# A change to a kernel

A Trainium2 kernel in raw Bass. Each change is traced through the code before it is run; then its result is given, and at the end why.

## The inputs

From the reference program:

~~~python
kernel_name = 'mk_gnn_resnorm_d2_gnn_r8_b1e5bc'
~~~

The reference program's inputs, by name, type and shape:

~~~text
x: float32 [6250, 128]
src: int32 [106250]
dst: int32 [106250]
edge_attr_64: float32 [106250, 64]
edge_weight: float32 [106250]
L0_gnn_w1: float32 [128, 128]
L0_gnn_w2: float32 [128, 128]
L0_gnn_a: float32 [1, 128]
L1_gnn_We1: float32 [64, 128]
L1_gnn_be1: float32 [128]
L1_gnn_We2: float32 [128, 128]
L1_gnn_be2: float32 [128]
L1_gnn_Wt: float32 [1, 128]
L1_gnn_bt: float32 [128]
L1_gnn_Wn1: float32 [256, 128]
L1_gnn_bn1: float32 [128]
L1_gnn_Wn2: float32 [128, 128]
L1_gnn_bn2: float32 [128]
~~~

## The kernel

This version passes the check below. Parts that the changes do not touch are left out, as marked.

~~~python
from contextlib import ExitStack
import concourse.bass as bass
from concourse import mybir
ALU = mybir.AluOpType
ACT = mybir.ActivationFunctionType
F32 = mybir.dt.float32
BF16 = mybir.dt.bfloat16
I32 = mybir.dt.int32
AX = mybir.AxisListType
P = 128
C = 128
NODES = 6250
EDGES = 106250
# ... lines 14 to 16 left out
EC = 64
NB = -(-NODES // P)
NCH = 7
NC = NB // NCH
QE = 512
NQ = -(-EDGES // QE)
QK = (P, NQ - P)
QF = QK[1] // 16 * 16 - 16
TAIL = EDGES - (NQ - 1) * QE
GQ, GT = 3, 12
NG = -(-NQ // GQ)
RG = 4
LASTQ = NQ - (NG - 1) * GQ
W = 64
NP = 6400
# ... lines 32 to 34 left out
QR = 32 // HEADS
NO_NODE = 30000
BIG = float(2 ** 100)
EPS = 1e-5
NT = -(-EDGES // P)
# ... lines 40 to 50 stand in the diff
assert NCH * NC == NB and NQ % RB == 0 and 16 <= QF < QK[1] <= P
def is_int(v):
    return isinstance(v, int)
def need(eng, sem, value):
    if is_int(value) and value <= 0:
        return
    eng.wait_ge(sem, value)
def build(nc, x, src, dst, attr, ew, w1, w2, a, We1, be1, We2, be2, Wt, bt, Wn1, bn1, Wn2, bn2,
          hi_d, y_d, x1_d, rel_d, scan_d, max_d, sum_d, agg_d, out):
    with ExitStack() as ctx:
        def sb(name, shape, dt=F32):
            return ctx.enter_context(nc.sbuf_tensor(name, shape, dt))
        def sem(name):
            return ctx.enter_context(nc.semaphore(name))
        T = sb("T", [P, 2 * NB, 3, C], BF16)
        acc = sb("acc", [P, 2, NP])
        G = sb("G", [P, RG, GT * C])
        Dbc = sb("Dbc", [P, RG, GT * P], BF16)
        ohT = sb("ohT", [P, GQ, QE], BF16)
        oh = sb("oh", [P, GT * W])
        msg = sb("msg", [P, GT * C])
        V = sb("V", [P, GQ, QE])
# ... lines 73 to 83 left out
        IDX = sb("IDX", [P, NQ * 4], I32)
        idx = sb("idx", [P, RG, GT], I32)
        baseR = sb("baseR", [1, NQ], I32)
# ... lines 87 to 112 left out
        TF = T[:, :, :, :].rearrange("p b k c -> p (b k c)").bitcast(F32)
# ... lines 114 to 129 left out
        back = oh[0:16, P:2 * P]
# ... lines 131 to 144 left out
        Dc, same, apart = V[:, 0, 0:P], V[:, 0, P:2 * P], V[:, 0, 2 * P:3 * P]
        xRT, u3, uM, atT = V[:, 1, 0:P], V[:, 1, P:2 * P], V[:, 1, 2 * P:3 * P], V[0:EC, 1, 3 * P:4 * P]
# ... lines 147 to 149 left out
        hR, at0, ew0 = R1[:, :], R2[:, 0:EC], R3[:, :]
        mOld, mTile, mNew, less = (XM[:, i * HEADS:(i + 1) * HEADS] for i in range(4))
        ones, baseF = R4[0:1, :], oh[0:1, 0:NQ]
        X1 = TF[:, 0:NB * C].rearrange("p (b c) -> p b c", b=NB)
        T2 = TF[:, NB * C:3 * NB * C]
        CW = NCH * C
        def chunk_buffers(at):
            return [T2[:, (at + i) * CW:(at + i + 1) * CW].rearrange("p (b c) -> p b c", b=NCH) for i in range(2)]
        xc = chunk_buffers(0)
        xs = chunk_buffers(2)
# ... lines 160 to 168 stand in the diff
        efS = G[:, 0, QE:2 * QE]
        zS = G[:, 1, 0:QE]
        hS = G[:, 1, QE:2 * QE]
        ohB = G[:, 2, 0:4 * W]
# ... lines 173 to 180 stand in the diff
        s_w2 = sem("second_weights_loaded")
        s_col = sem("columns_loaded")
        s_x = [sem(f"x_loaded_{c}") for c in range(NC)]
        s_fill = sem("fills_done")
# ... lines 185 to 210 left out
        s_g = [[sem(f"rows_gathered_{i}_{j}") for j in range(GQ)] for i in range(RG)]
        s_db = [sem(f"block_destinations_loaded_{i}") for i in range(RG)]
        s_ds = [sem(f"scan_destinations_loaded_{i}") for i in range(RG)]
# ... lines 214 to 234 left out
        s_agg = sem("aggregates_ready")
        s_acc = sem("aggregates_added")
        s_m = {n: sem("mid_" + n) for n in ("gT", "dmax", "rd", "gat", "xs", "st", "mv", "ve", "sd", "rs", "nm",
                                            "x1", "xT", "xTc", "y", "ys", "cl")}
# ... lines 239 to 246 stand in the diff
        s_x2 = sem("shares_added")
        s_f = {n: sem("last_" + n) for n in ("copy", "nr", "o", "xs", "st", "mv", "ve", "sd", "rs", "nm", "x1")}
        s_out = [sem(f"output_written_{i}") for i in range(2)]
        s_flag = sem("edges_judged")
        s_odd_q = sem("oddities_found")
        s_odd_s = sem("oddities_summed")
        s_pre = {"ones": s_oh, "base": s_exs, "dst": s_db[0], "rows": s_db[1], "fill": s_db[2], "tables": s_ds[0]}
        s_1 = {"turn": s_g[0][0], "idx": s_ds[1], "rows": s_g[0][1], "dc": s_g[0][2], "xt": s_g[1][0],
               "dt": s_g[1][1], "xc": s_g[1][2], "u": s_u, "v": s_v, "e": s_lk, "log": s_log, "lc": s_lc,
               "apart": s_mask, "lb": s_ohT, "lt": s_lt, "lm": s_r1, "tm": s_r2, "new": s_r3,
               "stored": s_g[2][0]}
# ... lines 258 to 268 stand in the diff
               "y": s_m["y"], "ys": s_m["ys"], "stored": s_yw[0], "back": s_yw[1]}
        s_passed = {n: sem("waits_passed_" + n) for n in ("sp", "pool", "pe", "dve", "act")}
        ctx.enter_context(nc.allow_non_contiguous_dma(reason="a few hundred words in all"))
        block = ctx.enter_context(nc.Block())
        def unit_of(unit, part, blocks):
            flat = T[:, :, :, :].rearrange("p b k c -> p b (k c)")
            if is_int(unit):
                return flat[:, 2 * UB * unit:2 * UB * unit + 2 * blocks:2, part * C:(part + 1) * C]
            return flat[:, bass.ds(2 * UB * unit, blocks, 2), part * C:(part + 1) * C]
        def passed(eng, name):
            eng.sem_inc(s_passed[name], 1)
        def quads(g):
            return LASTQ if is_int(g) and g == NG - 1 else GQ
        def run_steps(eng, step, lag=MLAG):
            for g in range(RG):
                step(g, g % RG, g // RG, None)
            turns = (NG - 1 - RG) // RG - 1
            with eng.Fori(0, lag - 1) as k:
                for i in range(RG):
                    step(RG * k + RG + i, i, k + 1, None)
            with eng.Fori(lag - 1, turns) as k:
                for i in range(RG):
                    step(RG * k + RG + i, i, k + 1, k + 1 - lag)
            for g in range(RG + RG * turns, NG + 2):
                step(g, g % RG, g // RG, g // RG - lag)
        def stage(g, lag):
            if is_int(g):
                return g - lag if 0 <= g - lag < NG else None
            return g - lag
        def later(q, lag):
            if is_int(q):
                return q - lag if 0 <= q - lag < NQ else None
            return q - lag
        def slot(r, k, lag):
# ... lines 303 to 318 stand in the diff
            for c in range(NC):
                b1 = min((c + 1) * NCH, FB)
                sp.dma_start(xN[:, c * NCH:b1, :],
                             x[c * NCH * P:b1 * P, :].rearrange("(b p) c -> p b c", p=P)).then_inc(s_x[c], 16)
            sp.wait_ge(s_fill, 6)
            sp.dma_start(xN[0:NODES - FB * P, FB, :], x[FB * P:NODES, :]).then_inc(s_x[NC - 1], 16)
            for u in range(NU + 1):
                b1 = min((u + 1) * UB, NB)
                sp.wait_ge(s_hic, u + 1)
                sp.dma_start(hi_d[u * UB * P:b1 * P, :].rearrange("(b p) c -> p b c", p=P),
                             hiS[:, u * UB:b1, :]).then_inc(s_hw, 16)
# ... lines 330 to 332 left out
            sp.dma_start(scan_d[H0 + NQ * QE:H0 + NQ * QE + 16 * P].rearrange("(p e) -> p e", e=P),
                         back).then_inc(s_sw, 16)
            for k, rows in enumerate(QK):
                at = k * P * QE
                sp.dma_start(scan_d[H0 + at:H0 + at + rows * QE].rearrange("(p e) -> p e", e=QE),
                             DS[0:rows, k, :]).then_inc(s_sw, 16)
                sp.dma_start(rel_d[at:at + rows * QE].rearrange("(p e) -> p e", e=QE),
                             D128[0:rows, k, :]).then_inc(s_sw, 16)
            for b0, b1, units in ((0, 4 * UB, 4), (4 * UB, 8 * UB, 8), (8 * UB, NB, NU + 1)):
                sp.wait_ge(s_h3, units)
                sp.dma_start(T[0:W, 2 * b0 + 1:2 * b1:2, :, :], T[W:P, 2 * b0:2 * b1:2, :, :]).then_inc(s_odd, 16)
                first = max(b0 - 1, 0)
                sp.dma_start(T[W:P, 2 * first + 1:2 * b1 - 1:2, :, :],
                             T[0:W, 2 * first + 2:2 * b1:2, :, :]).then_inc(s_odd, 16)
            sp.wait_ge(s_sw, 16 * 6)
            sp.wait_ge(s_flag, 1)
            with sp.If(sp.value_load(unusual[0:1, 0:1], min_val=0, max_val=1) > 0):
# ... lines 350 to 355 left out
                sp.wait_ge(s_2["turn"], NT + 1)
                with sp.Fori(0, NB) as b:
                    sp.wait_ge(s_2["back"], b + 1)
                    passed(sp, "sp")
                    sp.dma_start(oldR, sum_d[bass.ds(b * P, P), :]).then_inc(s_2["loaded"], 16)
                sp.wait_ge(s_2["back"], NB + 1)
                def load_x(c):
# ... lines 363 to 366 left out
                    if b1 < (c + 1) * NCH:
                        sp.dma_start(xc[c % 2][0:NODES - FB * P, NCH - 1, :], x[FB * P:NODES, :]).then_inc(s_mx[c % 2], 16)
# ... lines 369 to 372 left out
                for c in range(NC):
                    load_x(c + 2)
                    sp.wait_ge(s_m["ys"], c + 1)
                    sp.dma_start(y_d[c * CW:(c + 1) * CW, :].rearrange("(b p) c -> p b c", p=P),
                                 yS[c % 2]).then_inc(s_yw[c % 2], 16)
            with sp.Else():
                def step(g, s, n, m):
                    f = stage(g, 0)
                    if f is not None:
                        need(sp, s_ohT, GQ * (f - RG + 1))
                        cnt = quads(f) * QE
                        sp.dma_start(Dbc[:, s, 0:cnt],
                                     rel_d[bass.ds(f * (GQ * QE), cnt)].rearrange("(o e) -> o e", o=1)
                                     .to_broadcast([P, cnt])).then_inc(s_db[s], 16)
# ... lines 387 to 413 left out
                def store_rows(m):
                    sp.wait_ge(s_n["ys"], m + 1)
                    passed(sp, "sp")
                    sp.dma_start(rows_of(y_d, m), mYb).then_inc(s_n["stored"], 16)
# ... lines 418 to 420 left out
                b0 = MC * MB * P
# ... lines 422 to 424 left out
                sp.dma_start(xE[0:NODES - FB * P, MN - 1, :], x[FB * P:NODES, :]).then_inc(s_n["x"], 16)
                sp.wait_ge(s_u, NQ)
                sp.wait_ge(s_n["kept"], 16 * MC)
                sp.dma_start(X1[:, 0:MC * MB, :], x1_d.rearrange("(b p) c -> p b c", p=P)).then_inc(s_n["back"], 16)
                sp.wait_ge(s_n["ys"], MC + 1)
                sp.dma_start(y_d[b0:NB * P, :].rearrange("(b p) c -> p b c", p=P), yE).then_inc(s_n["stored"], 16)
                sp.wait_ge(s_acc, 2 * NQ)
            with sp.If(sp.value_load(unusual[0:1, 0:1], min_val=0, max_val=1) > 0):
                sp.wait_ge(s_m["cl"], 1)
                sp.dma_start(agg_d.rearrange("(p b) c -> p (b c)", p=P), accH[:, 0:NB * C]
                             ).then_inc(s_3["table"], 16)
                def load_tile(t, n):
                    sp.wait_ge(s_3["turn"], t + 1)
                    passed(sp, "sp")
                    sp.dma_start(at0[0:n, :], attr[bass.ds(t * P, n), :]).then_inc(s_3["at"], 16)
                    sp.dma_start(ew0[:, 0:n], ew[bass.ds(t * P, n)].rearrange("(o e) -> o e", o=1)
                                 .to_broadcast([P, n])).then_inc(s_3["ew"], 16)
# ... lines 442 to 444 left out
                sp.wait_ge(s_3["turn"], NT + 1)
                with sp.Fori(0, NB) as b:
                    sp.wait_ge(s_3["back"], b + 1)
                    passed(sp, "sp")
                    sp.dma_start(oldR[:, 0:C], agg_d[bass.ds(b * P, P), :]).then_inc(s_3["loaded"], 16)
                for c in range(NC):
                    sp.wait_ge(s_f["x1"], c + 1)
                    b1 = min((c + 1) * NCH, FB)
                    sp.dma_start(out[c * CW:b1 * P, :].rearrange("(b p) c -> p b c", p=P),
                                 yS[c % 2][:, 0:b1 - c * NCH, :]).then_inc(s_out[c % 2], 16)
                last = yS[(NC - 1) % 2]
                sp.dma_start(out[FB * P:NODES, :], last[0:NODES - FB * P, NCH - 1, :]).then_inc(s_out[(NC - 1) % 2], 16)
                sp.wait_ge(s_out[0], 16 * ((NC + 1) // 2 + NC % 2))
                sp.wait_ge(s_out[1], 16 * (NC // 2 + 1 - NC % 2))
            with sp.Else():
                def load(q, r, last=False):
                    need(sp, s_b["at"], q - RB + 1)
                    need(sp, s_b["tw"], q - RB + 1)
                    if not last:
# ... lines 464 to 470 stand in the diff
                    sp.wait_ge(s_b["cl"], 1)
                    sp.dma_start(atB[:, r, 0:full * EC].rearrange("p (t c) -> p t c", c=EC),
                                 attr[e0:e0 + full * P, :].rearrange("(t p) c -> p t c", p=P)).then_inc(s_at[r], 16)
# ... lines 474 to 502 stand in the diff
        def _(pool):
            pool.memset(ident[:, :], 0.0).then_inc(s_c2, 1)
            pool.memset(down[:, :], 0.0).then_inc(s_c2, 1)
            pool.memset(up[:, :], 0.0).then_inc(s_c2, 1)
# ... lines 507 to 518 left out
            pool.dma_start(baseR[:, :], dst[0:(NQ - 1) * QE + 1:QE].rearrange("(p q) -> p q", p=1)).then_inc(s_row, 16)
# ... lines 520 to 527 left out
            pool.dma_start(bn1B[:, :], bn1.rearrange("(o c) -> o c", o=1).to_broadcast([P, C])).then_inc(s_col, 16)
            pool.dma_start(bn2B[:, :], bn2.rearrange("(o c) -> o c", o=1).to_broadcast([P, C])).then_inc(s_col, 16)
            pool.wait_ge(s_flag, 1)
            pool.wait_ge(s_hw, 16 * (NU + 1))
            with pool.If(pool.value_load(unusual[0:1, 0:1], min_val=0, max_val=1) > 0):
                def gathered(row, table, k, done):
                    pool.indirect_dma_start(out=row, out_offset=None, in_=table,
                                            in_offset=bass.IndirectOffsetOnAxis(ap=idx[:, 0, k:k + 1], axis=0)
                                            ).then_inc(done, 16)
                def scattered(row, table, done):
                    pool.indirect_dma_start(out=table, out_offset=bass.IndirectOffsetOnAxis(ap=idx[:, 0, 1:2], axis=0),
                                            in_=row, in_offset=None).then_inc(done, 16)
                pool.wait_ge(s_pre["tables"], 32)
                pool.wait_ge(s_pre["rows"], 1)
                pool.sem_inc(s_1["turn"], 1)
                with pool.Fori(0, NT) as t:
                    pool.wait_ge(s_1["idx"], t + 1)
# ... lines 545 to 548 left out
                    pool.wait_ge(s_1["new"], t + 1)
                    passed(pool, "pool")
                    scattered(mNew, max_d[:, :], s_1["stored"])
                    pool.wait_ge(s_1["stored"], 16 * (t + 1))
                    pool.sem_inc(s_1["turn"], 1)
                pool.sem_inc(s_2["turn"], 1)
                with pool.Fori(0, NT) as t:
                    pool.wait_ge(s_2["idx"], t + 1)
# ... lines 557 to 560 left out
                    pool.wait_ge(s_2["new"], t + 1)
                    passed(pool, "pool")
                    scattered(newR, sum_d[:, :], s_2["stored"])
                    pool.wait_ge(s_2["stored"], 16 * (t + 1))
                    pool.sem_inc(s_2["turn"], 1)
            with pool.Else():
                def step(g, s, n, m):
# ... lines 568 to 573 left out
                    for t in range(quads(f) * 4):
                        pool.indirect_dma_start(
                            out=G[:, s, t * C:(t + 1) * C], out_offset=None, in_=hi_d[:, :],
                            in_offset=bass.IndirectOffsetOnAxis(ap=idx[:, s, t:t + 1], axis=0)).then_inc(s_g[s][t // 4], 16)
                run_steps(pool, step)
            with pool.If(pool.value_load(unusual[0:1, 0:1], min_val=0, max_val=1) > 0):
                def gathered(row, table, k):
                    pool.indirect_dma_start(out=row, out_offset=None, in_=table,
                                            in_offset=bass.IndirectOffsetOnAxis(ap=idx[:, 0, k:k + 1], axis=0)
                                            ).then_inc(s_3["rows"], 16)
                pool.wait_ge(s_yw[0], 16 * ((NC + 1) // 2))
                pool.wait_ge(s_yw[1], 16 * (NC // 2))
                pool.wait_ge(s_3["table"], 16)
                pool.sem_inc(s_3["turn"], 1)
                with pool.Fori(0, NT) as t:
                    pool.wait_ge(s_3["idx"], t + 1)
# ... lines 590 to 592 left out
                    pool.wait_ge(s_3["new"], t + 1)
                    passed(pool, "pool")
                    pool.indirect_dma_start(out=agg_d[:, :], out_offset=bass.IndirectOffsetOnAxis(ap=idx[:, 0, 1:2], axis=0),
                                            in_=newR[:, 0:C], in_offset=None).then_inc(s_3["stored"], 16)
                    pool.wait_ge(s_3["stored"], 16 * (t + 1))
                    pool.sem_inc(s_3["turn"], 1)
            with pool.Else():
                def gather_y(q, r):
                    pool.wait_ge(s_b["idx"], q + 1)
                    need(pool, s_b["zs"], q - RB + 1)
                    passed(pool, "pool")
# ... lines 604 to 610 stand in the diff
                with pool.Fori(0, NQ // RB - 1) as k:
                    for r in range(RB):
                        gather_y(k * RB + RB + r, r)
        HJ = ps[0:4]
        HI = ps[4:4 + HR]
        def units_after(c):
            return range(max(c - 1, 0) * NCH // UB, (c * NCH // UB if c < NC else NU + 1))
# ... lines 618 to 621 left out
        def _(act):
# ... lines 623 to 638 left out
            def keep_hi(u):
                b0, b1 = u * UB, min((u + 1) * UB, NB)
                act.wait_ge(s_hp, u + 1)
                act.activation(hiS[:, b0:b1, :].rearrange("p b c -> p (b c)"), HI[u % HR][:, 0:(b1 - b0) * C],
                               ACT.Copy).then_inc(s_hic, 1)
            for c in range(NC + 1):
                if c < NC:
                    act.wait_ge(s_xt, c + 1)
                    for i, w_ in ((0, 4), (1, 3)):
                        act.activation(xT[:, c * CW + i * 512:c * CW + i * 512 + w_ * P],
                                       ps[2 * (c % 2) + i][:, 0:w_ * P], ACT.Copy).then_inc(s_xtc, 1)
                for u in units_after(c):
                    keep_hi(u)
            def stage_idx(f, s):
                cnt = quads(f) * 4
                act.activation(idx[:, s, 0:cnt], IDX[:, bass.ds(f * GT, cnt)], ACT.Copy).then_inc(s_idx, 1)
# ... lines 655 to 657 left out
            def second_part(unit, r, blocks=UB):
                act.wait_ge(s_hr, unit + 1)
                act.activation(unit_of(unit, 1, blocks), hjr[:, r, 0:blocks, :], ACT.Copy).then_inc(s_h2, 1)
            def first_part(unit, r, blocks=UB):
                act.wait_ge(s_hh, unit + 1)
                act.activation(unit_of(unit, 0, blocks), HJ[r][:, 0:blocks * C].rearrange("p (b c) -> p b c", b=blocks),
                               ACT.Copy).then_inc(s_h1, 1)
# ... lines 665 to 668 left out
            act.wait_ge(s_hw, 16 * (NU + 1))
# ... lines 670 to 686 left out
            with act.If(act.value_load(unusual[0:1, 0:1], min_val=0, max_val=1) > 0):
# ... lines 688 to 691 left out
                with act.Fori(0, NT) as t:
                    act.wait_ge(s_1["turn"], t + 1)
                    stage_rows(t, (IDX, DSTi, DSTx), s_1["idx"])
                    act.wait_ge(s_1["xt"], t + 1)
                    act.activation(xRT, ps[0][:, 0:P], ACT.Copy).then_inc(s_1["xc"], 1)
                    act.wait_ge(s_1["u"], t + 1)
                    act.activation(u3, ps[2][:, 0:P], ACT.Copy, scale=0.3).then_inc(s_1["v"], 1)
                    act.wait_ge(s_1["log"], t + 1)
                    act.activation(LG[:, bass.ds(t * HEADS, HEADS)], ps[3][:, 0:HEADS], ACT.Copy).then_inc(s_1["lc"], 1)
                with act.Fori(0, NT) as t:
                    act.wait_ge(s_2["turn"], t + 1)
# ... lines 703 to 705 left out
                for c in range(NC + 1):
                    if c >= 1:
                        act.wait_ge(s_m["xT"], c)
                        need(act, s_m["y"], c - 1)
                        act.activation(x1T[:, 0:512], ps[2][:, :], ACT.Copy).then_inc(s_m["xTc"], 1)
                        act.activation(x1T[:, 512:CW], ps[3][:, 0:CW - 512], ACT.Copy).then_inc(s_m["xTc"], 1)
# ... lines 712 to 714 left out
            with act.Else():
                def step(g, s, n, m):
                    f, b, p = stage(g, 0), stage(g, 1), stage(g, 2)
                    nq = quads(f) if f is not None else 0
                    def scaled(j):
# ... lines 720 to 723 left out
                        act.activation(V[:, j, :], U[j][:, :], ACT.Copy, scale=0.3).then_inc(s_v, 1)
                    nodes = m is not None and (not is_int(m) or m < MC)
                    if nodes and s == 0:
# ... lines 727 to 732 left out
                        act.activation(mD[:, :], accD[:, cut], ACT.Copy).then_inc(s_n["copy"], 1)
                    scaled(0)
                    if nodes and s == 1:
                        act.wait_ge(s_n["copy"], m + 1)
                        passed(act, "act")
                        act.activation(accH[:, bass.ds(m * (MB * P), MB * P)], AwP[:, 0:1].to_broadcast([P, MB * P]),
                                       ACT.Copy).then_inc(s_n["zero"], 1)
                    if p is not None:
                        act.wait_ge(s_ext, p + 1)
                        need(act, s_agg, GQ * p)
                        act.activation(EXs[:, :, 1:DC],
                                       EXp[:, HALO * HEADS:(HALO + GT) * HEADS].rearrange("p (t h) -> p t h", h=HEADS),
                                       ACT.Copy).then_inc(s_exs, 1)
                    scaled(1)
                    if nodes and s == 2:
                        act.wait_ge(s_n["xT"], m + 1)
                        act.activation(mT[:, :], AG[1][:, 0:MB * P], ACT.Copy).then_inc(s_n["xTc"], 1)
# ... lines 750 to 758 left out
                act.activation(V[:, 1, :], ps[1][:, :], ACT.Copy).then_inc(s_n["xTc"], 1)
            with act.If(act.value_load(unusual[0:1, 0:1], min_val=0, max_val=1) > 0):
                with act.Fori(0, NT) as t:
                    act.wait_ge(s_3["turn"], t + 1)
                    act.activation(idx[:, 0, 0:1], IDX[:, bass.ds(t, 1)], ACT.Copy)
                    act.activation(idx[:, 0, 1:2], DSTi[:, bass.ds(t, 1)], ACT.Copy).then_inc(s_3["idx"], 1)
                    act.wait_ge(s_3["h1"], t + 1)
                    act.activation(r1T, ps[2][:, 0:P], ACT.Relu, bias=cols[:, 1:2]).then_inc(s_3["r1"], 1)
                    act.wait_ge(s_3["ew"], 16 * (t + 1))
                    act.activation(twT, ew0, ACT.Sigmoid, bias=cols[:, 4:5], scale=cols[:, 3:4]).then_inc(s_3["tw"], 1)
                    act.wait_ge(s_3["zs"], t + 1)
                    act.activation(hR, zR, ACT.Relu).then_inc(s_3["h"], 1)
                for c in range(NC):
                    deviation(c, s_f)
                    need(act, s_out[c % 2], 16 * (c // 2))
# ... lines 774 to 787 stand in the diff
                    if z is not None:
                        act.wait_ge(s_b["zs"], z + 1)
                        need(act, s_b["agg"], z)
                        act.activation(hS, zS, ACT.Relu).then_inc(s_b["h"], 1)
                        if not is_int(z) or z + RB < NQ:
                            stage_b(z + RB, (r - 3) % RB)
                    if h is not None:
# ... lines 795 to 802 stand in the diff
        @block.vector
        def _(dve):
            steps = [0]
            def settled(ins):
                steps[0] += 1
                ins.then_inc(s_own, 1)
                dve.wait_ge(s_own, steps[0])
# ... lines 810 to 817 left out
            dve.memset(back, -BIG).then_inc(s_fill, 1)
# ... lines 819 to 834 left out
            last = msg[:, 2 * QE:2 * QE + 2].unsqueeze(2)
# ... lines 836 to 839 left out
            settled(dve.tensor_tensor(equal, D4[:, :, 0:QE:P], D4[:, :, P - 1:QE:P], ALU.is_equal))
            dve.scalar_tensor_tensor(out=odd[:, 3:5].unsqueeze(2), in0=D4[:, :, QE - 1:QE], scalar=float(NO_NODE),
                                     in1=last, op0=ALU.is_lt, op1=ALU.mult)
            settled(dve.scalar_tensor_tensor(out=odd[:, 5:13].rearrange("p (k t) -> p k t", k=2),
# ... lines 844 to 847 left out
            settled(dve.tensor_scalar(B64i[:, :], D4i[:, :, 0], -W, None, ALU.bitwise_and))
            settled(dve.tensor_copy(B64[:, :], B64i[:, :]))
            for k in range(2):
                ins = dve.tensor_scalar(D128[:, k, :], D4[:, k, :], B64[:, k:k + 1], None, ALU.subtract)
            ins.then_inc(s_p, 1)
            dve.wait_ge(s_odd_s, 1)
            dve.wait_ge(s_row, 16)
            late = small[0:1, 24:26]
# ... lines 856 to 862 stand in the diff
            settled(dve.tensor_scalar(first[:, 0:MC], iotaF[0:1, 0:MC], float(MB * P), float(MB * P), ALU.mult, ALU.add))
            settled(dve.tensor_tensor(ahead[:, 0:MC], first[:, 0:MC],
                                      baseR[0:1, q0:q0 + (MC - 1) * GQ * RG + 1:GQ * RG], ALU.is_gt))
            settled(dve.tensor_reduce(late[:, 0:1], ahead[:, 0:MC], AX.X, ALU.add))
            settled(dve.tensor_tensor(late[:, 1:2], late[:, 1:2], late[:, 0:1], ALU.add))
            dve.tensor_scalar(unusual[:, :], late[:, 1:2], 1.0, None, ALU.min).then_inc(s_flag, 1)
            for i in range(4):
                lst, k = i // 2, i % 2
                to = (IDX, R64)[lst][:, k * P * 4:(k * P + QK[k]) * 4].rearrange("p (q j) -> p j q", j=4)
# ... lines 872 to 876 left out
            settled(dve.tensor_scalar(tabR[:, :], baseR[:, :], -W, None, ALU.bitwise_and))
# ... lines 878 to 899 left out
            dve.wait_ge(s_h3, NU + 1)
            dve.wait_ge(s_hh, NU + 1)
            def moments(c, S):
                dve.wait_ge(S["xs"], c + 1)
# ... lines 904 to 937 left out
            dve.memset(acc[:, 0, :], 0.0).then_inc(s_zero, 1)
            dve.wait_ge(s_flag, 1)
            with dve.If(dve.value_load(unusual[0:1, 0:1], min_val=0, max_val=1) > 0):
                dve.memset(acc[:, 1, :], 0.0).then_inc(s_zero, 1)
                dve.memset(ones, 1.0).then_inc(s_pre["ones"], 1)
                dve.tensor_copy(baseF, baseR[:, :]).then_inc(s_pre["base"], 1)
# ... lines 944 to 951 left out
                dve.tensor_copy(DSTi, DSTf).then_inc(s_pre["rows"], 1)
                def spread_destination(t, S):
                    dve.wait_ge(S["turn"], t + 1)
                    dve.tensor_copy(Dc, DSTf[:, bass.ds(t, 1)].to_broadcast([P, P])).then_inc(S["dc"], 1)
                    dve.wait_ge(S["dc"], t + 1)
# ... lines 957 to 977 left out
                    dve.tensor_tensor(mNew, mTile, mOld, ALU.max).then_inc(s_1["new"], 1)
                with dve.Fori(0, NT) as t:
                    spread_destination(t, s_2)
                    dve.tensor_scalar(same, ps[1][:, 0:P], Dc[:, 0:1], None, ALU.is_equal).then_inc(s_2["same"], 1)
# ... lines 982 to 989 left out
                    dve.tensor_tensor(newR, ps[0][:, 0:C + DC], oldR, ALU.add).then_inc(s_2["new"], 1)
                dve.wait_ge(s_2["turn"], NT + 1)
                dve.sem_inc(s_2["back"], 1)
# ... lines 993 to 995 left out
                    dve.tensor_copy(accD[:, bass.ds(b * P, P)], ps[1][0:DC, 0:P]).then_inc(s_2["back"], 1)
# ... lines 997 to 1018 left out
                        dve.tensor_tensor(xs[c % 2], xs[c % 2], xc[c % 2], ALU.add).then_inc(s_m["xs"], 1)
# ... lines 1020 to 1030 left out
            with dve.Else():
# ... lines 1032 to 1139 left out
                    dve.tensor_tensor(flat, flat, att[:, 0:n * C], ALU.add).then_inc(s_n["xs"], 1)
# ... lines 1141 to 1170 left out
                dve.wait_ge(s_n["back"], 16)
                dve.wait_ge(s_n["x1"], MC + 1)
            def add_shares(b):
                dve.tensor_scalar(share, bn2B[:, :], count[:, bass.ds(b, 1)], None,
                                  ALU.mult).then_inc(s_share, 1)
                dve.wait_ge(s_share, b + 1)
                row = X1[:, bass.ds(b, 1), :].rearrange("p b c -> p (b c)")
                dve.scalar_tensor_tensor(out=row, in0=row, scalar=2.0, in1=share, op0=ALU.mult,
                                         op1=ALU.add).then_inc(s_x2, 1)
            with dve.If(dve.value_load(unusual[0:1, 0:1], min_val=0, max_val=1) > 0):
                dve.memset(accH, 0.0).then_inc(s_m["cl"], 1)
                dve.wait_ge(s_m["cl"], 1)
                with dve.Fori(0, NT) as t:
                    spread_destination(t, s_3)
                    dve.tensor_scalar(same, ps[1][:, 0:P], Dc[:, 0:1], None, ALU.is_equal).then_inc(s_3["same"], 1)
                    dve.wait_ge(s_3["t"], t + 1)
                    dve.tensor_copy(atT, ps[0][0:EC, 0:P]).then_inc(s_3["tc"], 1)
# ... lines 1188 to 1192 left out
                    dve.wait_ge(s_3["rows"], 32 * (t + 1))
                    dve.tensor_tensor(zR, ps[4][:, 0:C], hiT, ALU.add).then_inc(s_3["zs"], 1)
                    dve.wait_ge(s_3["sum"], t + 1)
                    dve.tensor_tensor(newR[:, 0:C], ps[5][:, 0:C], oldR[:, 0:C], ALU.add).then_inc(s_3["new"], 1)
# ... lines 1197 to 1199 left out
                dve.wait_ge(s_3["turn"], NT + 1)
                dve.sem_inc(s_3["back"], 1)
                with dve.Fori(0, NB) as b:
                    dve.wait_ge(s_3["bt"], b + 1)
                    dve.tensor_copy(accH[:, bass.ds(b * P, P)], ps[0][:, 0:P]).then_inc(s_3["back"], 1)
                for c in range(NC):
# ... lines 1206 to 1212 left out
                    ins.then_inc(s_f["xs"], 1)
                    moments(c, s_f)
                    factors(c, s_f)
            with dve.Else():
                def finish(m, n, o, x1, xf, yf):
                    dve.wait_ge(s_f["o"], m + 1)
                    dve.tensor_tensor(xf, x1, o, ALU.add).then_inc(s_f["xs"], 1)
                    dve.wait_ge(s_f["xs"], m + 1)
# ... lines 1221 to 1238 left out
                def edge(q, r, k, m):
                    g4, z, e = later(q, 4), later(q, 3), later(q, 2)
                    t = later(q, 0)
                    if g4 is not None:
                        dve.wait_ge(s_b["agg"], g4 + 1)
                        need(dve, s_b["acc"], g4)
                        base = dve.value_load(baseR[0:1, bass.ds(g4, 1)], min_val=0, max_val=NODES - 1)
                        w_ = accH[:, bass.ds(base, W)]
                        dve.tensor_tensor(w_, ps[4][:, 0:W], w_, ALU.add).then_inc(s_b["acc"], 1)
                    if z is not None:
                        rr, kk = slot(r, k, 3)
                        dve.wait_ge(s_gy[rr], 64 * (kk + 1))
                        dve.wait_ge(s_b["z"], z + 1)
                        need(dve, s_b["h"], z)
                        dve.tensor_tensor(zS, ps[3][:, :], Yb[:, rr, :], ALU.add).then_inc(s_b["zs"], 1)
                        need(dve, s_b["agg"], z)
                        dve.tensor_tensor(ohB.rearrange("p (t n) -> p t n", n=W),
                                          iotaF[:, :].unsqueeze(1).to_broadcast([P, 4, W]),
                                          R64[:, bass.ds(z * 4, 4)].unsqueeze(2).to_broadcast([P, 4, W]),
                                          ALU.is_equal).then_inc(s_b["oh"], 1)
                    if e is not None:
                        dve.wait_ge(s_b["ef"], e + 1)
                        dve.wait_ge(s_b["tw"], e + 1)
                        need(dve, s_b["z"], e)
                        dve.scalar_tensor_tensor(out=efS, in0=ps[2][:, :], scalar=cols[:, 2:3], in1=twS,
                                                 op0=ALU.add, op1=ALU.mult).then_inc(s_b["efs"], 1)
                    if t is not None:
# ... lines 1266 to 1287 stand in the diff
                normalise(LOOPED, rest, xr, yr)
        @block.tensor
        def _(pe):
            pe.wait_ge(s_c, 4)
            def project(unit, banks, turns, half, copied, done):
                need(pe, copied, unit - turns + 1)
                for b in range(unit * UB, min((unit + 1) * UB, NB)):
                    c0 = b % UB * C
# ... lines 1296 to 1304 left out
            for c in range(NC + 1):
# ... lines 1306 to 1312 left out
                for u in units_after(c):
                    if u == 0:
                        pe.wait_ge(s_w, 16)
                    pe.wait_ge(s_xtc, 2 * ((min((u + 1) * UB, NB) - 1) // NCH + 1))
# ... lines 1317 to 1331 left out
            pe.wait_ge(s_hr, NU + 1)
            def bank(first, i):
                return ps[first + i // 4][:, (i % 4) * P:(i % 4 + 1) * P]
            with pe.If(pe.value_load(unusual[0:1, 0:1], min_val=0, max_val=1) > 0):
# ... lines 1336 to 1338 left out
                def turn_destination(t, S):
                    pe.wait_ge(S["dc"], t + 1)
                    passed(pe, "pe")
                    pe.transpose(ps[1][:, 0:P], Dc, ident[:, :]).then_inc(S["dt"], 1)
                with pe.Fori(0, NT) as t:
                    turn_destination(t, s_1)
                    pe.wait_ge(s_1["rows"], 48 * (t + 1))
# ... lines 1346 to 1361 left out
                with pe.Fori(0, NT) as t:
                    turn_destination(t, s_2)
                    pe.wait_ge(s_2["same"], t + 1)
                    pe.wait_ge(s_2["r"], t + 1)
                    passed(pe, "pe")
                    pe.matmul(ps[0][:, 0:C + DC], same, R, start=True, stop=True).then_inc(s_2["sum"], 1)
                with pe.Fori(0, NB) as b:
                    pe.wait_ge(s_2["loaded"], 16 * (b + 1))
# ... lines 1370 to 1373 left out
                pe.wait_ge(s_2["back"], NB + 1)
# ... lines 1375 to 1394 left out
            with pe.Else():
                def step(g, s, n, m):
# ... lines 1397 to 1427 left out
                    def logit(of, at, j, i):
                        t = 4 * j + i
                        tile = E[:, j, i * P:(i + 1) * P]
                        first = is_int(of) and of == 0
# ... lines 1432 to 1499 left out
                    if nodes and s != 1:
                        pe.wait_ge(s_n[("xs", None, "xTc", "ys")[s]], m + 1)
# ... lines 1502 to 1524 left out
            with pe.If(pe.value_load(unusual[0:1, 0:1], min_val=0, max_val=1) > 0):
                with pe.Fori(0, NT) as t:
                    turn_destination(t, s_3)
                    pe.wait_ge(s_3["at"], 16 * (t + 1))
                    passed(pe, "pe")
                    pe.transpose(ps[0][0:EC, 0:P], at0, ident[:, :]).then_inc(s_3["t"], 1)
# ... lines 1531 to 1539 left out
                    pe.wait_ge(s_3["same"], t + 1)
                    pe.wait_ge(s_3["h"], t + 1)
                    passed(pe, "pe")
                    pe.matmul(ps[5][:, 0:C], same, hR, start=True, stop=True).then_inc(s_3["sum"], 1)
                with pe.Fori(0, NB) as b:
                    pe.wait_ge(s_3["loaded"], 16 * (b + 1))
                    passed(pe, "pe")
                    pe.transpose(ps[0][:, 0:P], oldR[:, 0:C], ident[:, :]).then_inc(s_3["bt"], 1)
                pe.wait_ge(s_3["back"], NB + 1)
# ... lines 1549 to 1554 left out
            with pe.Else():
                def edge(q, r, k, m):
                    g4, z, e, h, t = (later(q, lag) for lag in (4, 3, 2, 1, 0))
                    if g4 is not None:
                        pe.wait_ge(s_b["h"], g4 + 1)
                        pe.wait_ge(s_b["oh"], g4 + 1)
                        need(pe, s_b["acc"], g4)
                        for i in range(4):
                            ins = pe.matmul(ps[4][:, 0:W], hS[:, i * C:(i + 1) * C], ohB[:, i * W:(i + 1) * W],
                                            start=(i == 0), stop=(i == 3))
                        ins.then_inc(s_b["agg"], 1)
                    if z is not None:
                        pe.wait_ge(s_b["efs"], z + 1)
                        need(pe, s_b["zs"], z)
                        for i in range(4):
                            ins = pe.matmul(ps[3][:, i * C:(i + 1) * C], efS[:, i * P:(i + 1) * P], wN1[:, 1, :],
                                            start=True, stop=True)
                        ins.then_inc(s_b["z"], 1)
                    if e is not None:
                        pe.wait_ge(s_b["r1"], e + 1)
                        need(pe, s_b["efs"], e)
                        pe.matmul(ps[2][:, :], wE2[:, :], r1S, start=True, stop=True).then_inc(s_b["ef"], 1)
                    if h is not None:
                        pe.wait_ge(s_b["atc"], h + 1)
                        need(pe, s_b["r1"], h)
# ... lines 1580 to 1593 stand in the diff
                run_edges(pe, edge)
                pe.wait_ge(s_b["acc"], NQ)
                for i in range(rest):
                    n0 = (LOOPED + i) * P
                    ins = pe.matmul(ps[6][:, i * C:(i + 1) * C], accH[:, n0:n0 + P], wN2[:, :], start=True, stop=True)
# ... lines 1599 to 1624 left out
~~~

## The check

Each version is built for the chip and then run in the instruction-level simulator with its race detector on. The run must end, and the outputs must be finite and agree with the reference within bounds. A version can fail by a data race, a semaphore race, a deadlock, NaN or inf, wrong values, a read of memory that it has not written, or a refusal by the build. The simulator fills memory that was never written with NaN and refuses most reads of bytes that still belong to an earlier tile. The race detector takes semaphore waits and drains, with what follows from them, as order. Queue order serves between TensorE's matmuls and transposes, except in the row-tile case below; on another engine it does not order a compute instruction's write after an earlier compute instruction's read, whatever the distance. It also counts as data races, when nothing orders them, two engines on one PSUM bank and 32-partition quadrant, reads included; two matmuls from different row tiles of one tiling mode into one bank and quadrant; and two Pool instructions in which different Q7 cores both read or both write the same 16 partitions, the cores being counted from each operand's start partition. A wait on an engine's compute instruction covers its earlier compute instructions. Most reads of SBUF or PSUM bytes last written under another tensor's name are refused, padding included.

## Change 1, to the kernel above

~~~diff
--- before.py
+++ after.py
@@ -40,11 +40,12 @@
 UB = 4
 NU = NB // UB
 HR = 3
-RB = 4
-assert NQ // RB - 3 == NB and NU * UB + 1 == NB and NU % HR == 0 and NU % 4 == 0
-LAG = 7
+RB = 8
+BQ = 4
+assert NQ // BQ - 3 == NB and NU * UB + 1 == NB and NU % HR == 0 and NU % 4 == 0
+LAG = 8
 NEWTON = 11
-LOOPED = NQ // RB + 1 - LAG
+LOOPED = NQ // BQ + 1 - LAG
 MB, MLAG = 3, 3
 MC = 15
 MN = NB - MC * MB
@@ -160,9 +161,10 @@
         yS = chunk_buffers(4)
         x1T = T2[:, 6 * CW:7 * CW]
         T3 = T2[:, 7 * CW:2 * NB * C]
-        Yb = T3[:, 0:RB * QE].rearrange("p (r c) -> p r c", r=RB)
-        ewB = T3[:, RB * QE:2 * RB * QE].rearrange("p (r c) -> p r c", r=RB)
-        atB = T3[:, 2 * RB * QE:2 * RB * QE + RB * 4 * EC].rearrange("p (r c) -> p r c", r=RB)
+        Yb = T2[:, 0:RB * QE].rearrange("p (r c) -> p r c", r=RB)
+        ewB = T2[:, RB * QE:2 * RB * QE].rearrange("p (r c) -> p r c", r=RB)
+        atB = T2[:, 2 * RB * QE:2 * RB * QE + RB * 4 * EC].rearrange("p (r c) -> p r c", r=RB)
+        T4 = T2[:, 2 * RB * QE + RB * 4 * EC:2 * NB * C]
         atS = msg[0:EC, 0:QE]
         r1S = msg[:, QE:2 * QE]
         twS = G[:, 0, 0:QE]
@@ -173,8 +175,10 @@
         accH = acc[:, 0, :]
         mXb, mTb, mYb = (v[:, :].rearrange("p (b c) -> p b c", b=MB) for v in (mX, mT, mY))
         xE, tE, yE = (V[:, i, :].rearrange("p (b c) -> p b c", b=MN) for i in range(3))
-        xF, aF, yF = xs[0][:, 0, :], xs[0][:, 1, :], yS[0][:, 0, :]
         rest = NB - LOOPED
+        xF, aF, yF = (T4[:, i * C:(i + 1) * C] for i in range(3))
+        xr, yr = (T4[:, (3 + i * rest) * C:(3 + (i + 1) * rest) * C] for i in range(2))
+        yrB = yr.rearrange("p (b c) -> p b c", b=rest)
         accD = acc[0:DC, 1, :]
         ps = [ctx.enter_context(nc.psum_tensor(f"ps{i}", [P, 512], F32)) for i in range(8)]
         s_w = sem("weights_loaded")
@@ -239,8 +243,7 @@
         s_mx = [sem(f"mid_x_loaded_{i}") for i in range(2)]
         s_yw = [sem(f"y_written_{i}") for i in range(2)]
         s_gy = [sem(f"y_gathered_{i}") for i in range(RB)]
-        s_at = [sem(f"attributes_loaded_{i}") for i in range(RB)]
-        s_ew = [sem(f"edge_weights_loaded_{i}") for i in range(RB)]
+        s_at = [sem(f"edges_loaded_{i}") for i in range(RB)]
         s_b = {n: sem("edge_" + n) for n in ("at", "atc", "h1", "r1", "ef", "tw", "efs", "z", "zs", "h", "oh",
                                              "agg", "acc", "idx", "cl")}
         s_share = sem("shares_ready")
@@ -258,11 +261,11 @@
         s_2 = {"turn": s_g[2][1], "idx": s_r4, "rows": s_g[2][2], "dc": s_sh1, "dt": s_sh2, "same": s_lx,
                "less": s_xm, "ex": s_exp, "r": s_msg, "sum": s_agg, "new": s_acc, "stored": s_g[3][0],
                "back": s_g[3][1], "loaded": s_g[3][2], "t": s_ext}
-        s_3 = {"table": s_ew[1], "turn": s_at[1], "idx": s_b["idx"], "rows": s_gy[0], "dc": s_at[2],
-               "dt": s_at[3], "same": s_b["oh"], "at": s_at[0], "ew": s_ew[0], "t": s_b["at"],
+        s_3 = {"table": s_at[5], "turn": s_at[1], "idx": s_b["idx"], "rows": s_gy[0], "dc": s_at[2],
+               "dt": s_at[3], "same": s_b["oh"], "at": s_at[0], "ew": s_at[4], "t": s_b["at"],
                "tc": s_b["atc"], "h1": s_b["h1"], "r1": s_b["r1"], "ef": s_b["ef"], "tw": s_b["tw"],
                "efs": s_b["efs"], "z": s_b["z"], "zs": s_b["zs"], "h": s_b["h"], "sum": s_b["agg"],
-               "new": s_b["acc"], "stored": s_gy[1], "back": s_ew[2], "loaded": s_ew[3], "bt": s_gy[2]}
+               "new": s_b["acc"], "stored": s_gy[1], "back": s_at[6], "loaded": s_at[7], "bt": s_gy[2]}
         s_n = {"x": s_mx[0], "copy": s_m["nm"], "zero": s_m["cl"], "t": s_m["gT"], "max": s_m["dmax"], "rd": s_m["rd"],
                "att": s_m["gat"], "xs": s_m["xs"], "st": s_m["st"], "mv": s_m["mv"], "nr": s_m["sd"],
                "rs": s_m["rs"], "x1": s_m["x1"], "kept": s_mx[1], "xT": s_m["xT"], "xTc": s_m["xTc"],
@@ -303,16 +306,19 @@
             d = r - lag
             return d % RB, k + d // RB
         def run_edges(eng, edge):
+            def block_at(k, r):
+                return k * (RB // BQ) + (r // BQ - LAG)
+            first = LAG * BQ // RB
             for q in range(2 * RB):
                 edge(q, q % RB, q // RB, None)
-            with eng.Fori(2, LAG) as k:
+            with eng.Fori(2, first) as k:
                 for r in range(RB):
                     edge(k * RB + r, r, k, None)
-            with eng.Fori(LAG, NQ // RB - 1) as k:
+            with eng.Fori(first, NQ // RB - 1) as k:
                 for r in range(RB):
-                    edge(k * RB + r, r, k, k - LAG)
+                    edge(k * RB + r, r, k, block_at(k, r))
             for q in range(NQ - RB, NQ + 4):
-                edge(q, q % RB, q // RB, q // RB - LAG)
+                edge(q, q % RB, q // RB, block_at(q // RB, q % RB))
         @block.sync
         def _(sp):
             FB = NB - 1
@@ -464,7 +470,7 @@
                         sp.dma_start(atB[:, r, :].rearrange("p (t c) -> p t c", c=EC),
                                      attr[bass.ds(q * QE, QE), :].rearrange("(t p) c -> p t c", p=P)).then_inc(s_at[r], 16)
                         sp.dma_start(ewB[:, r, :], ew[bass.ds(q * QE, QE)].rearrange("(o e) -> o e", o=1)
-                                     .to_broadcast([P, QE])).then_inc(s_ew[r], 16)
+                                     .to_broadcast([P, QE])).then_inc(s_at[r], 16)
                         return
                     full = TAIL // P
                     e0 = q * QE
@@ -474,29 +480,36 @@
                     sp.dma_start(atB[0:TAIL - full * P, r, full * EC:(full + 1) * EC],
                                  attr[e0 + full * P:EDGES, :]).then_inc(s_at[r], 16)
                     sp.dma_start(ewB[:, r, 0:TAIL], ew[e0:EDGES].rearrange("(o e) -> o e", o=1)
-                                 .to_broadcast([P, TAIL])).then_inc(s_ew[r], 16)
+                                 .to_broadcast([P, TAIL])).then_inc(s_at[r], 16)
                 def store(m):
                     sp.wait_ge(s_f["x1"], m + 1)
                     sp.dma_start(out[bass.ds(m * P, P), :], yF).then_inc(s_out[0], 16)
+                def turn(k, stores):
+                    for r in range(RB):
+                        if stores and r % BQ == 0:
+                            store(k * (RB // BQ) + (r // BQ - LAG - 1))
+                        q = k * RB + RB + r
+                        load(q, r, is_int(q) and q == NQ - 1)
+                first = (LAG + 2) * BQ // RB
                 for q in range(RB):
                     load(q, q)
-                with sp.Fori(0, LAG + 1) as k:
-                    for r in range(RB):
-                        load(k * RB + RB + r, r)
-                with sp.Fori(LAG + 1, NQ // RB - 2) as k:
-                    store(k - LAG - 1)
-                    for r in range(RB):
-                        load(k * RB + RB + r, r)
-                store(NQ // RB - 3 - LAG)
-                for q in range(NQ - RB, NQ):
-                    load(q, q % RB, q == NQ - 1)
-                for m in range(NQ // RB - 2 - LAG, LOOPED):
+                with sp.Fori(0, first - 1) as k:
+                    turn(k, False)
+                for r in range(RB):
+                    if r >= BQ:
+                        if r == BQ:
+                            store(0)
+                    load(first * RB + r, r)
+                with sp.Fori(first, NQ // RB - 2) as k:
+                    turn(k, True)
+                turn(NQ // RB - 2, True)
+                for m in range((NQ // RB - 1) * (RB // BQ) - LAG - 1, LOOPED):
                     store(m)
                 sp.wait_ge(s_f["x1"], LOOPED + 1)
                 b0 = LOOPED * P
-                sp.dma_start(out[b0:FB * P, :].rearrange("(b p) c -> p b c", p=P), yS[1][:, 0:rest - 1, :]
+                sp.dma_start(out[b0:FB * P, :].rearrange("(b p) c -> p b c", p=P), yrB[:, 0:rest - 1, :]
                              ).then_inc(s_out[1], 16)
-                sp.dma_start(out[FB * P:NODES, :], yS[1][0:NODES - FB * P, rest - 1, :]).then_inc(s_out[1], 16)
+                sp.dma_start(out[FB * P:NODES, :], yrB[0:NODES - FB * P, rest - 1, :]).then_inc(s_out[1], 16)
                 sp.wait_ge(s_out[0], 16 * LOOPED)
                 sp.wait_ge(s_out[1], 32)
         @block.gpsimd
@@ -604,7 +617,8 @@
                     for t in range(4):
                         pool.indirect_dma_start(
                             out=Yb[:, r, t * C:(t + 1) * C], out_offset=None, in_=y_d[:, :],
-                            in_offset=bass.IndirectOffsetOnAxis(ap=idx[:, r, t:t + 1], axis=0)).then_inc(s_gy[r], 16)
+                            in_offset=bass.IndirectOffsetOnAxis(ap=idx[:, r % RG, 4 * (r // RG) + t:4 * (r // RG) + t + 1],
+                                                                axis=0)).then_inc(s_gy[r], 16)
                 pool.wait_ge(s_n["stored"], 16 * (MC + 1))
                 for q in range(RB):
                     gather_y(q, q)
@@ -774,14 +788,14 @@
                     scale_rows(c, s_f, xs[c % 2], yS[c % 2])
             with act.Else():
                 def stage_b(q, r):
-                    act.activation(idx[:, r, 0:4], IDX[:, bass.ds(q * 4, 4)], ACT.Copy).then_inc(s_b["idx"], 1)
+                    act.activation(idx[:, r % RG, 4 * (r // RG):4 * (r // RG) + 4], IDX[:, bass.ds(q * 4, 4)], ACT.Copy).then_inc(s_b["idx"], 1)
                 for q in range(RB):
                     stage_b(q, q)
                 def edge(q, r, k, m):
                     z, e, h = later(q, 3), later(q, 2), later(q, 1)
                     if e is not None:
                         rr, kk = slot(r, k, 2)
-                        act.wait_ge(s_ew[rr], 16 * (kk + 1))
+                        act.wait_ge(s_at[rr], 32 * (kk + 1) + 16 * (is_int(e) and e == NQ - 1))
                         need(act, s_b["efs"], e)
                         act.activation(twS, ewB[:, rr, :], ACT.Sigmoid, bias=cols[:, 4:5],
                                        scale=cols[:, 3:4]).then_inc(s_b["tw"], 1)
@@ -795,8 +809,8 @@
                         act.wait_ge(s_b["h1"], h + 1)
                         need(act, s_b["ef"], h)
                         act.activation(r1S, ps[1][:, :], ACT.Relu, bias=cols[:, 1:2]).then_inc(s_b["r1"], 1)
-                    if r == 0 and m is not None and (not is_int(m) or m < LOOPED):
-                        act.wait_ge(s_b["acc"], (m + LAG - 1) * RB)
+                    if r % BQ == 0 and m is not None and (not is_int(m) or m < LOOPED):
+                        act.wait_ge(s_b["acc"], (m + (LAG - 1)) * BQ)
                         need(act, s_f["o"], m)
                         act.activation(aF, accH[:, bass.ds(m * P, P)], ACT.Copy).then_inc(s_f["copy"], 1)
                 run_edges(act, edge)
@@ -856,7 +870,7 @@
             first = oh[0:1, 2 * P:2 * P + LOOPED]
             ahead = oh[0:1, 3 * P:3 * P + LOOPED]
             settled(dve.tensor_scalar(first, iotaF[0:1, 0:LOOPED], float(P), float(P), ALU.mult, ALU.add))
-            settled(dve.tensor_tensor(ahead, first, baseR[0:1, (LAG - 1) * RB:(LAG - 1 + LOOPED) * RB:RB], ALU.is_gt))
+            settled(dve.tensor_tensor(ahead, first, baseR[0:1, (LAG - 1) * BQ:(LAG - 1 + LOOPED) * BQ:BQ], ALU.is_gt))
             settled(dve.tensor_reduce(late[:, 0:1], ahead, AX.X, ALU.add))
             settled(dve.tensor_tensor(late[:, 1:2], late[:, 0:1], ps[7][0:1, 0:1], ALU.add))
             q0 = GQ * (RG * MLAG - 3)
@@ -1266,22 +1280,21 @@
                         dve.wait_ge(s_b["at"], t + 1)
                         need(dve, s_b["h1"], t)
                         dve.tensor_copy(atS, ps[0][0:EC, :]).then_inc(s_b["atc"], 1)
-                    if not is_int(q) and r == 0:
-                        add_shares(k - 2)
+                    if r % BQ == 0 and (not is_int(q) or q >= 2 * RB):
+                        add_shares(k * (RB // BQ) + (r // BQ - 2 * RB // BQ))
                     if m is not None and (not is_int(m) or m < LOOPED):
-                        if r == 2:
+                        if r % BQ == 2:
                             dve.wait_ge(s_x2, m + 1)
                             finish(m, 1, ps[5][:, 0:C], X1[:, bass.ds(m, 1), :].rearrange("p b c -> p (b c)"), xF, yF)
-                        if r == 3:
+                        if r % BQ == 3:
                             scale(m, 1)
                             need(dve, s_out[0], 16 * m)
                             normalise(m, 1, xF, yF)
-                    if is_int(q) and q == NQ - 2:
+                    if is_int(q) and q == NQ - 5:
                         dve.wait_ge(s_b["tw"], NQ - RB)
                         dve.memset(atB[:, RB - 1, :], 0.0)
                         dve.memset(ewB[:, RB - 1, :], 0.0).then_inc(s_b["cl"], 1)
                 run_edges(dve, edge)
-                xr, yr = (v[:, 0:rest, :].rearrange("p b c -> p (b c)") for v in (xs[1], yS[1]))
                 dve.wait_ge(s_x2, NB)
                 finish(LOOPED, rest, ps[6][:, 0:rest * C], X1[:, LOOPED:NB, :].rearrange("p b c -> p (b c)"), xr, yr)
                 scale(LOOPED, rest)
@@ -1580,14 +1593,14 @@
                         pe.matmul(ps[1][:, :], wE1[:, :], atS, start=True, stop=True).then_inc(s_b["h1"], 1)
                     if t is not None:
                         last = is_int(t) and t == NQ - 1
-                        pe.wait_ge(s_at[r], 16 * (k + 1) + 16 * last)
+                        pe.wait_ge(s_at[r], 32 * (k + 1) + 16 * last)
                         need(pe, s_b["atc"], t)
                         passed(pe, "pe")
                         for i in range(4):
                             ins = pe.transpose(ps[0][0:EC, i * P:(i + 1) * P], atB[:, r, i * EC:(i + 1) * EC],
                                                ident[:, :])
                         ins.then_inc(s_b["at"], 1)
-                    if r == 1 and m is not None and (not is_int(m) or m < LOOPED):
+                    if r % BQ == 1 and m is not None and (not is_int(m) or m < LOOPED):
                         pe.wait_ge(s_f["copy"], m + 1)
                         need(pe, s_f["xs"], m)
                         pe.matmul(ps[5][:, 0:C], aF, wN2[:, :], start=True, stop=True).then_inc(s_f["o"], 1)
~~~

### Trace

1. The hunks in order.
- Constants: RB 4→8, new BQ=4, LAG 7→8, LOOPED from BQ.
- `Yb`, `ewB`, `atB` move from `T3` to the start of `T2`; new `T4`.
- `xF, aF, yF, xr, yr, yrB` move to `T4`.
- `s_ew` is removed; `s_at` counts both loads.
- `s_3` aliases move to `s_at[4..7]`.
- `run_edges`: `block_at`, new loop bounds.
- SP: ew loads increment `s_at`; new `turn`; last stores read `yrB`.
- Pool and ACT: `idx` slot becomes `[r % RG, 4*(r // RG)...]`.
- ACT: wait on `s_at`; `aF` copy at `r % BQ == 0`.
- DVE: `baseR` stride, `add_shares`, memsets at `NQ - 5`.
- PE: `s_at` threshold; `wN2` matmul at `r % BQ == 1`.

2. Numbers. NB=49, NQ=208, TAIL=106250−105984=266, CW=896, NC=7. Asserts: 52−3=49 and 208%8=0. LOOPED=52+1−8=45, rest=4. Semaphores: `s_gy` gains four, and four `s_at` plus four `s_ew` become eight `s_at`, so the net growth is four.

3. Layout. `T2` has 12544 columns. `Yb` 0:4096, `ewB` 4096:8192, `atB` 8192:10240, `T4` 10240:12544 (2304 columns). `T4` use ends at (3+8)·128=1408, which fits. Four PSUM blocks give `ps[6][:, 0:512]`, one bank. `idx` columns reach 8 of GT=12. `iotaF[0:1, 0:45]` shrinks. The `baseR` slice 28:208:4 has 45 entries, matching LOOPED. All views are of tensor `T`, so no name changes.

4. Do the moved buffers meet earlier users of `T`? `X1` is `TF[:, 0:6272]`, apart from `T2`. The table `T` is read in the first Else branch. SP passes `sp.wait_ge(s_u, NQ)` and `sp.wait_ge(s_acc, 2 * NQ)` before its loads. Pool waits `s_n["stored"]`, whose last increment is an SP DMA issued after `sp.wait_ge(s_u, NQ)`. The chunk buffers `xc`, `xs`, `yS` in the printed lines belong to the `unusual` branches. The PE lines that read `T` are left out. DVE and ACT first write `T4` deep in the loop, behind those loads.

5. `run_edges`. first=32//8=4. Static q 0..15, `Fori(2,4)` q 16..31, `Fori(4,25)` q 32..199, static 200..211. `block_at(4,0)`=0, `block_at(24,4)`=41, q=200→42, 204→43, 208→44. Blocks 0..44 each appear once. For q=208..211, r%4 covers 0..3, so block 44 completes.

6. `add_shares`. The index is 2k+r//4−4: q=16→0, q=199 region→45, q=200→46, 204→47, 208→48. That makes 49 calls, so `dve.wait_ge(s_x2, NB)` is met. Block m is finished at q=4m+34 and its share was added at q=4m+16.

7. ACT wait `(m + 7) * 4` at q=4m+32 needs `acc` ≥ q−4. DVE's edge q−1 adds quad q−5, bringing the count to q−4; it is reachable. For m=44 it needs 204. Do later adds overlap the block being copied? Quads from 4m+28 on have base ≥ 128(m+1), which the `ahead` test with the same index enforces, or else the `unusual` path runs. The test moves four quads later, so it is looser than before.

8. SP loop. first=40//8=5. Initial loads 0..7; `Fori(0,4)` loads 8..39; static loads 40..47 with `store(0)` before load 44. `Fori(5,24)`: k=5 stores 1 and 2, loads 48..55; k=23 stores 37, 38. `turn(24)` stores 39, 40 and loads 200..207. The tail range 50−9=41..44 follows. There are 45 stores, matching `16 * LOOPED`.

9. Is there a cycle through the stores? `store(m)` precedes load 4m+44 and needs DVE at edge 4m+35, which needs loads up to about 4m+35, already issued. DVE's `need(dve, s_out[0], 16 * m)` at edge 4m+35 needs `store(m-1)`, issued after load 4m+39. That load needs `at` and `tw` ≥ 4m+32; `tw` reaches it at ACT edge 4m+33, which needs `efs` ≥ 4m+31, from DVE edge 4m+32. That precedes 4m+35, so there is no cycle. One `yF` store is in flight at a time.

10. Merged `s_at`. Each load gives 32, and both consumers wait for the full 32(k+1). The Trainium skill, page "DMA: Bandwidth & Descriptors", warns that a shared semaphore can be filled by a later DMA's early increments. The next load into the slot waits `at` and `tw` ≥ q−7, meaning PE and ACT have both passed their waits for quad q−8. The last load has three DMAs, 48 in all: k=25 gives 832+16=848, and 25·32+48=848. For ACT, e=207 at q=209, r=1: d=−1, slot 7, kk=26−1=25, also 848.

11. `idx` reuse. `stage_b(z + RB, (r - 3) % RB)` follows `act.wait_ge(s_b["zs"], z + 1)`, which follows DVE's wait on the `s_gy` count of quad z. The old indices are therefore consumed. `s_gy` counts stay 64 per quad.

12. The memsets. Slot 7 last held quad 199 and next receives 207. The code stands at the end of DVE edge 203, after `dve.wait_ge(s_b["tw"], NQ - RB)`, that is `tw` ≥ 200. `tw` counts one per quad from e=0, so 200 covers the sigmoid of e=199, the reader of `ewB[:, 7, :]`. DVE has in fact already waited `tw` ≥ 202 for e=201. For `atB[:, 7, :]`, `dve.wait_ge(s_b["at"], t + 1)` at t=203 covers PE's transposes of quad 199. Are the loads of 199 ordered? PE waited on them first. Load 207 waits `s_b["cl"]`; the increment on the second memset covers the first.

13. Does `cl` close a cycle? DVE edge 203 needs loads up to 203, issued before 207. It also normalises m=42 and needs `s_out[0]` ≥ 672, that is stores 0..41. Step 9 assumed `store(m-1)` precedes load 4m+40, but step 8 shows the pattern breaks at the tail: `store(41)` is in the range after `turn(24)`, so it is issued after load 207.

14. Follow it. q=203: r=3, m=`block_at(25,3)`=50+0−8=42, below 45. The order in `edge` is `scale`, `need(dve, s_out[0], 16 * m)`, `normalise`, and only then the `q == NQ - 5` memsets with `.then_inc(s_b["cl"], 1)`. SP in `turn(24)` issues stores 39 and 40, giving stores 0..40, 41·16=656 on `s_out[0]`. It then reaches load 207 and stops at `sp.wait_ge(s_b["cl"], 1)`. DVE needs 672. `store(41)` lies behind that SP wait, and `cl` lies behind the DVE wait. In this branch no other printed line increments `s_out[0]` or `s_b["cl"]`, and neither is aliased into an earlier phase's table.

15. Check against the passing code. There the tail range began at 52−2−7=43, so stores 0..42 preceded load 207. The memsets stood at q=206, and the last `s_out` wait before them was q=203, m=50−7=43, needing 16·43, stores 0..42. It was met exactly. The new code is one store short.

16. Weighing. No earlier race follows from the printed lines; the riskiest, the move to the front of `T2`, is covered by the waits in step 4. The cycle between SP and DVE holds on every schedule of the usual branch. The run is expected to hang near its end, SP waiting on `edge_cl` and DVE on `output_written_0` at 656.

Verdict before the run: it deadlocks (chance of passing: 4 in 100).

### Result

The version deadlocked.

~~~text
DeadlockException: Deadlock detected!
simulate(): machine quiescent with 5 timeline(s) still parked — deadlock:
  Core 0: DVE waits for SP, SP waits for DVE.
  The program has branches, so an instruction said to be still to come may never run.
  Core 0: DVE is stuck at I-8335 (EventSemaphore, just before kernel.py:1250): output_written_0 (Sem245) is 656 and must be >= 672. SP I-888 (DMACopy, kernel.py:486) would add 16, but comes 3 instructions after I-884, where SP is stuck; 3 more instructions would add to it.
  Core 0: SP is stuck at I-884 (DMACopy, kernel.py:478): edge_cl (Sem231) is 0 and must be >= 1. DVE I-8339 (Memset, kernel.py:1296) would add 1, but comes 3 instructions after I-8335, where DVE is stuck.
  Core 0: ACT is stuck at I-3614 (EventSemaphore, just before kernel.py:805): edge_zs (Sem225) is 201 and must be >= 202. DVE I-8359 (TensorTensor, kernel.py:1267) would add 1, but comes 11 instructions after I-8335, where DVE is stuck; 6 more instructions would add to it.
  Core 0: PL is stuck at I-13612 (EventSemaphore): barrier_Pool_Activation_PE_DVE_SP_gather (Sem96) is 0 and must be >= 4. PE I-13605 (Drain, just after kernel.py:1611) would add 1, but comes 107 instructions after I-13455, where PE is stuck; 3 more instructions would add to it.
  Core 0: PE is stuck at I-13455 (EventSemaphore, just before kernel.py:1576): edge_h (Sem226) is 201 and must be >= 202. ACT I-3615 (Activation, kernel.py:805) would add 1, but comes 1 instruction after I-3614, where ACT is stuck; 6 more instructions would add to it.
~~~

## Trying a fix

Step 14 already found this cycle. Its wait for 672 is DVE I-8335, behind which stands the memset raising `edge_cl`; SP I-884 is load 207's clear wait, ahead of `store(41)`, I-888. The clear must precede edge 203's output wait; edge 202 has none, and `store(40)` suffices.

~~~diff
--- before.py
+++ after.py
@@ -1291,5 +1291,5 @@
                             need(dve, s_out[0], 16 * m)
                             normalise(m, 1, xF, yF)
-                    if is_int(q) and q == NQ - 5:
+                    if is_int(q) and q == NQ - 6:
                         dve.wait_ge(s_b["tw"], NQ - RB)
                         dve.memset(atB[:, RB - 1, :], 0.0)
~~~

At edge 202 DVE has waited for `at` 203 and `tw` 201, so both readers of quad 199 in slot 7 are finished. Its last output wait was at edge 199, for 656, which `store(40)` before load 204 supplies. Load 207 then goes out and `store(41)` follows, needing only edge 199. Blocks 43 and 44 find their stores in the tail. The memsets themselves gain no race; the risk is a tail fault that the hang hid. Chance of passing: 91 in 100.

The patched version passed the check.

The pass bears out that signalling `cl` one edge earlier breaks the cycle, and it shows no second fault in the simulator; the patched version was not run on a chip. The patch cures the fault: the memsets keep their waits, no wait is added, and no part of the change is given up. Placing the memsets ahead of the `r % BQ == 3` work in edge 203 would also serve by the printed code, but was not run.

## Why change 1 failed

The rule comes from the code: every `s_out[0]` wait that DVE meets ahead of the memsets must be met by stores that SP issues ahead of load 207's wait for `cl`. The original kernel met it exactly: its last such wait needed 43 stores, and 43 came first.

A chip would hang too (not run): the Trainium skill, "Debugging Trainium Hangs", lists unsatisfiable semaphore waits as a cause.

The trace in hindsight. Steps 13 and 14 found the order that decides the case, and step 15 recounts the passing code correctly.

Step 9, "so there is no cycle", is false for m = 42: load 4m+39 = 207 also waits on `s_b["cl"]`, which that step omitted.

Step 13, "the pattern breaks at the tail", is false: `store(41)` follows load 4·42+39 = 207, exactly as the pattern gives. The exception is that load's extra `cl` wait.

Step 4 rested on left-out PE lines that read `T`. The patched version keeps the moved buffers and the merged `s_at`, so the checker has no objection to steps 4 and 10; that settles nothing about the chip. The trace named no second fault.

To carry over. When a change of ring depth or lag moves a one-off signal such as `cl` within an unrolled tail, list the waits that precede it on its engine, in that same iteration and before it. Check that each can be met by increments that do not themselves stand behind a wait for that signal, on whichever engine issues them.
